# A change to a kernel

A Trainium2 kernel in raw Bass. Each change is traced through the code before it is run; then its result is given, and at the end why.

## The inputs

From the reference program:

~~~python
kernel_name = 'mk_seq_preln_d1_jaxref_r8_865fb7'
~~~

The reference program's inputs, by name, type and shape:

~~~text
L0_attn_hidden_states: float32 [8, 256, 256]
L0_attn_wq: float32 [2048, 256]
L0_attn_wk: float32 [512, 256]
L0_attn_wv: float32 [512, 256]
L0_attn_wo: float32 [256, 2048]
L0_attn_wq_s: float32 [2048, 256]
L0_attn_wk_s: float32 [512, 256]
L0_attn_wv_s: float32 [512, 256]
L0_attn_wo_s: float32 [256, 2048]
L0_ffn_gate_kernel: float32 [256, 8]
L0_ffn_w0_kernel: float32 [8, 256, 512]
L0_ffn_w1_kernel: float32 [8, 256, 512]
L0_ffn_wo_kernel: float32 [8, 512, 256]
~~~

## The kernel

This version passes the check below. Parts that the changes do not touch are left out, as marked.

~~~python
from contextlib import ExitStack
import numpy as np
import concourse.bass as bass
import concourse.mybir as mybir
F32 = mybir.dt.float32
F32R = mybir.dt.float32r
BF16 = mybir.dt.bfloat16
I32 = mybir.dt.int32
U32 = mybir.dt.uint32
ALU = mybir.AluOpType
ACT = mybir.ActivationFunctionType
AX = mybir.AxisListType
P = 128
BATCH, SEQ, EMB = 8, 256, 256
HEADS, KV_HEADS, HD = 32, 8, 64
GROUP = HEADS // KV_HEADS
KT = EMB // P
TT = SEQ // P
TILES = BATCH * TT
TOKENS = BATCH * SEQ
# ... lines 21 to 27 left out
EXPERTS, MLP = 8, 512
MT = MLP // P
BLOCKS = TOKENS * 2 // P + EXPERTS - 1
ROW = EMB + 2
RSQRT_MAGIC = 1597463007.0
SILU = ACT.Silu
RING = 3
WI, WO = 2 * KT * MLP, MT * EMB
HALF_WI = WI // 2
# ... lines 37 to 49 left out
KEPT_FIRST = len(KEPT) - KEPT_LAST
def full_blocks(experts):
    return -(-experts * (FIRST_TILES * P * 2 // EXPERTS - (P - 1)) // P)
EARLY_BLOCKS = full_blocks(EXPERTS)
LATE_BLOCKS = BLOCKS - EARLY_BLOCKS
THREE_FROM = 15
# ... lines 56 to 58 left out
def shape_constants():
# ... lines 60 to 66 left out
    ident = np.eye(P, dtype=np.float32)
    before = (q < k).astype(np.float32)
# ... lines 69 to 72 left out
    earlier = np.tril(np.ones((EXPERTS, EXPERTS), np.float32), -1).reshape(-1)
# ... lines 74 to 80 left out
def attention(nc, ctx, sems, t, r, rt):
    def sb(name, shape, dt=F32):
        return ctx.enter_context(nc.sbuf_tensor(name, shape, dt))
    def sem(name):
        return sems.enter_context(nc.semaphore(name))
    raw, ident, x_bank = r["raw"], r["ident"], r["x_bank"]
# ... lines 87 to 97 left out
    xT_hi = sb("xT_hi", [P, 2, KT, SEQ], F32R)
    xT_lo = sb("xT_lo", [P, 2, KT, SEQ], F32R)
# ... lines 100 to 108 left out
    def kept(kind, i):
        n = KEPT.index((kind, i))
        held, at = (w, n) if n < KEPT_FIRST else (w_last, n - KEPT_FIRST)
        return held[:, at, 0, :], held[:, at, 1, :]
    stats, moments, rstd, newton = r["stats"], r["moments"], r["rstd"], r["newton"]
    neg_max, sums, inv_sums = r["neg_max"], r["sums"], r["inv_sums"]
# ... lines 115 to 117 left out
    def bank(name):
        return ctx.enter_context(nc.psum_tensor(name, [P, 512], F32))
# ... lines 120 to 135 left out
    xT_lo_done = sem("xT_lo_done")
# ... lines 137 to 142 left out
    s_ps = sem("s_ps")
# ... lines 144 to 153 left out
    TURNS = BATCH * KV_HEADS
    LAST = BATCH - 1
# ... lines 156 to 163 left out
    def prepares(b, g):
        return turn_of(b, g) + 2 < TURNS
# ... lines 166 to 181 left out
    def sync(sp):
        def load_piece(i):
            if i >= SLOTS:
                sp.wait_ge(w_split, i - SLOTS + 1)
            sp.dma_start(raw[:, i % SLOTS, :], t["w_attn"][:, i, :]).then_inc(raw_in[i % SLOTS], 16)
        def move_q(m, s, first=False):
            sp.wait_ge(q_rotated, m + 1)
            if not first:
                sp.wait_ge(s_ps, (m - 1) * GROUP)
            for odd in range(2):
                for a in range(2):
                    at = odd * HD + a * 32
                    sp.dma_start(qT[at:at + 32, s, :, :], rotated[odd:P:2, s, a, :]).then_inc(q_in[s], 16)
        def move_k(b, half):
            sp.wait_ge(k_rotated, 2 * b + half + 1)
            if b > 0:
                sp.wait_ge(s_ps, (b * KV_HEADS + half * HALF + HALF - KV_HEADS) * GROUP)
            for a in range(2):
                for copy in range(2):
                    at = copy * HD + a * 32
                    sp.dma_start(kT[at:at + 32, half, :, :], k_cos[:, a, :]).then_inc(k_in[half], 16)
# ... lines 203 to 221 left out
        def preload(g):
            if g == 5:
                sp.wait_ge(r["order_done"], 1)
                sp.wait_ge(q_ps, LAST * KV_HEADS + 4)
                rt["load_slot"](sp, 0)
                sp.wait_ge(k_ps, 2 * BATCH)
                sp.wait_ge(v_ps, 2 * BATCH)
                rt["load_slot"](sp, 1)
            if g == 6:
                rt["store_weights"](sp, 0)
                sp.wait_ge(q_rotated, TURNS)
                for i in range(2):
                    sp.wait_ge(q_in[i], 64 * (TURNS // 2))
                rt["load_w_out"](sp, 0)
# ... lines 236 to 248 stand in the diff
                         x_all[:, b * TT:(b + 1) * TT, :]).then_inc(r["out_started"], 16)
        x_dram = t["x"].rearrange("b (t p) e -> p (b t) e", p=P)
        sp.dma_start(x_all[:, 0:TT, :], x_dram[:, 0:TT, :]).then_inc(x_first_in, 16)
        sp.dma_start(ident[:, :], t["ident"]).then_inc(r["ident_in"], 16)
        load_piece(0)
# ... lines 254 to 258 left out
        move_q(0, 0, True)
        load_piece(SLOTS)
        load_piece(SLOTS + 1)
        move_q(1, 1, True)
        for i in range(SLOTS + 2, SLOTS + EARLY):
# ... lines 264 to 273 stand in the diff
        rt["load_slot"](sp, 6)
        sp.wait_ge(y_added, BATCH)
        sp.dma_start(t["out"][LAST].rearrange("(t p) e -> p t e", p=P),
                     x_all[:, LAST * TT:TILES, :]).then_inc(r["out_last"], 16)
        rt["store_last_rows"](sp)
        rt["load_slot"](sp, 7)
        sp.wait_ge(r["out_last"], 16)
        rt["load_w_out"](sp, 7)
        rt["store_weights"](sp, 1)
    def tensor(pe):
        def x_transposes(b):
            pe.wait_ge(xn_done, b + 1)
            for k in range(KT):
                for tt in range(TT):
                    mm = nc.tensor.transpose(x_bank[:, (k * TT + tt) * P:(k * TT + tt + 1) * P],
                                             xn[:, tt, k * P:(k + 1) * P], ident[:, :])
            mm.then_inc(xT_ps, 1)
        def columns(b, hi, lo, a):
            n = 0
            for k in range(KT):
                at = k * 2 * P + a * P
                for x, part in ((xT_hi, hi), (xT_lo, hi), (xT_hi, lo)):
                    mm = nc.tensor.matmul(x_bank[:, a * SEQ:(a + 1) * SEQ], part[:, at:at + P], x[:, b % 2, k, :],
                                          start=(n == 0), stop=(n == 3 * KT - 1))
                    n += 1
            return mm
# ... lines 300 to 303 left out
        def project_q(b, g, first=0, end=12, bank=x_bank):
            hi, lo = kept("q", g)
            if first == 0:
                weights_split(b, "q", g)
                if g == 0:
                    pe.wait_ge(xT_lo_done, b + 1)
            parts = ((xT_hi, hi), (xT_lo, hi), (xT_hi, lo))
            for i in range(first, end):
                a, k, (x, part) = i // 6, i // 3 % KT, parts[i % 3]
                at = k * 2 * P + a * P
                mm = nc.tensor.matmul(bank[:, a * SEQ:(a + 1) * SEQ], part[:, at:at + P], x[:, b % 2, k, :],
                                      start=(i % 6 == 0), stop=(i % 6 == 5))
            if end == 12:
                mm.then_inc(q_ps, 1)
        def project_k(b, half):
            hi, lo = weights_split(b, "k", half)
            if half == 0:
                pe.wait_ge(xT_lo_done, b + 1)
            for a in range(2):
                mm = columns(b, hi, lo, a)
            mm.then_inc(k_ps, 1)
        def project_v(b, half):
            hi, lo = weights_split(b, "v", half)
            for tt in range(TT):
                n = 0
                for k in range(KT):
                    for x, part in ((xT_hi, hi), (xT_lo, hi), (xT_hi, lo)):
                        mm = nc.tensor.matmul(x_bank[:, tt * SEQ:(tt + 1) * SEQ], x[:, b % 2, k, tt * P:(tt + 1) * P],
                                              part[:, k * 2 * P:(k + 1) * 2 * P],
                                              start=(n == 0), stop=(n == 3 * KT - 1))
                        n += 1
            mm.then_inc(v_ps, 1)
        def bank_read(b, g):
            what, of, half = projects(b, g)
            if what == "x":
                pe.wait_ge(xT_lo_done, of + 1)
# ... lines 340 to 349 left out
            else:
                pe.wait_ge(q_parts, min(turn_of(b, g) + 3, TURNS))
# ... lines 352 to 382 left out
        def scores(b, g):
# ... lines 384 to 387 left out
            for pair in range(PAIRS):
                if n > 0:
                    pe.wait_ge(s_read, (n - 1) * GROUP + 2 * pair + 2)
                for tt in range(TT):
                    for odd in range(2):
                        rows = slice(odd * HD, odd * HD + HD)
                        mm = nc.tensor.matmul(s_bank[2 * pair + odd][:, tt * SEQ:tt * SEQ + (tt + 1) * P],
                                              qT[rows, g % 2, pair, tt * P:(tt + 1) * P],
                                              kT[rows, g // HALF, g % HALF, 0:(tt + 1) * P], start=True, stop=True)
                mm.then_inc(s_ps, 2)
        def prob_transposes(b, g, h):
# ... lines 399 to 402 left out
            for at in range(0, 3 * P, P):
                mm = nc.tensor.transpose(p_bank[:, at:at + P], probs[:, h, at:at + P], ident[:, :])
            mm.then_inc(pT_ps, 1)
        def values(b, g):
            n = turn_of(b, g)
            pe.wait_ge(pT_done, n * GROUP + GROUP)
# ... lines 409 to 412 left out
            for pair in range(PAIRS):
                for kt in range(TT):
                    for odd in range(2):
# ... lines 416 to 418 left out
                        if kt == 0:
                            mm = nc.tensor.matmul(o_bank[rows, pair * SEQ:(pair + 1) * SEQ], v, pT[:, n % 2, h, 0:2 * P],
                                                  start=(pair == 0), stop=False, skip_group_check=True)
                        else:
                            mm = nc.tensor.matmul(o_bank[rows, pair * SEQ + P:(pair + 1) * SEQ], v,
                                                  pT[:, n % 2, h, 2 * P:3 * P], start=False, stop=True,
                                                  skip_group_check=True)
            mm.then_inc(o_ps, 1)
        def output(b, g, first=0, end=12):
            hi, lo = kept("o", g)
            if first == 0:
                weights_split(b, "o", g)
                pe.wait_ge(o_lo_done, turn_of(b, g) + 1)
                if g == 0 and b > 0:
                    pe.wait_ge(y_added, b)
            parts = ((oT_hi, hi), (oT_lo, hi), (oT_hi, lo))
            for i in range(first, end):
                tt, pair, (o, part) = i // 6, i // 3 % PAIRS, parts[i % 3]
                mm = nc.tensor.matmul(y_bank[:, tt * EMB:(tt + 1) * EMB], o[:, pair, tt * P:(tt + 1) * P],
                                      part[:, pair * EMB:(pair + 1) * EMB],
                                      start=(g == 0 and i == 0), stop=(g == KV_HEADS - 1 and i % 6 == 5),
                                      skip_group_check=True)
            if g == KV_HEADS - 1 and end == 12:
                mm.then_inc(y_ps, 1)
        def turn(b, g):
# ... lines 444 to 454 left out
            if past(b, g, 2):
                output(*back(b, g, 2), 0, 12 if whole else 4)
            if past(b, g, 1):
                prob_transposes(*back(b, g, 1), 3)
            if past(b, g, 2) and not whole:
                output(*back(b, g, 2), 4, 12)
            other_projection(b, g)
            prob_transposes(b, g, 0)
        def keep_busy(n):
            for i in range(n):
                nc.tensor.matmul(s_bank[0][:, 0:P], ident[:, :], ident[:, :], start=True, stop=True)
        pe.wait_ge(r["ident_in"], 16)
        keep_busy(9)
        x_transposes(0)
        keep_busy(7)
        project_k(0, 0)
        project_q(0, 0, bank=y_bank)
        project_q(0, 1, bank=o_bank)
# ... lines 473 to 476 left out
        output(LAST, KV_HEADS - 2)
        prob_transposes(LAST, KV_HEADS - 1, 3)
        values(LAST, KV_HEADS - 1)
        def last_output():
            output(LAST, KV_HEADS - 1)
        return last_output
    def scalar(act):
        def x_hi(b):
            act.wait_ge(xT_ps, b + 1)
            nc.scalar.copy(xT_hi[:, b % 2, :, :],
                           x_bank[:, :].rearrange("p (k q) -> p k q", k=KT)).then_inc(xT_hi_done, 1)
        def copy_v(b, half):
# ... lines 489 to 491 left out
            nc.scalar.copy(v_all[:, :, half * HALF * HD:(half + 1) * HALF * HD],
                           x_bank[:, :].rearrange("p (t c) -> p t c", t=TT)).then_inc(v_done, 1)
        def exponentials(b, g, h):
            i = turn_of(b, g) * GROUP + h
            act.wait_ge(s_read, i + 1)
            if i >= GROUP:
                act.wait_ge(probs_done, i - GROUP + 1)
            nc.scalar.activation(exps[:, h, 0:P], masked[:, h, 0:P], ACT.Exp, bias=neg_max[:, h, 0:1], scale=-1.0,
                                 accum_out=sums[:, h, 0:1])
            nc.scalar.activation(exps[:, h, P:3 * P], masked[:, h, P:3 * P], ACT.Exp, bias=neg_max[:, h, 1:2],
                                 scale=-1.0, accum_out=sums[:, h, 1:2]).then_inc(exp_done, 1)
        def copy_probs(b, g, h):
            n = turn_of(b, g)
            act.wait_ge(pT_ps, n * GROUP + h + 1)
            nc.scalar.copy(pT[:, n % 2, h, :], p_bank[:, 0:3 * P]).then_inc(pT_done, 1)
        def out_hi(b, g):
            act.wait_ge(o_ps, turn_of(b, g) + 1)
            nc.scalar.copy(oT_hi[:, :, :], o_bank[:, :].rearrange("p (pair q) -> p pair q", pair=PAIRS)).then_inc(o_hi_done, 1)
        def split_w(i):
            act.wait_ge(raw_in[i % SLOTS], 16 * (i // SLOTS + 1))
            nc.scalar.copy(kept(*PIECES_ATTN[i])[0], raw[:, i % SLOTS, :]).then_inc(w_hi_done, 1)
# ... lines 513 to 515 left out
        def turn(b, g):
# ... lines 517 to 537 left out
            if (b, g) == (LAST, 3):
                rt["gap_exp"](act, 0)
            if (b, g) == (LAST, 7):
                rt["lane_codes_scaled"](act, 0)
            exponentials(b, g, 2)
            exponentials(b, g, 3)
# ... lines 544 to 551 stand in the diff
                for copy in range(2):
                    at = copy * HD + a * 32
                    act.dma_start(kT[at:at + 32, 0, :, :], k_cos[:, a, :]).then_inc(k_in[0], 16)
        split_w(0)
        split_w(1)
        x_hi(0)
        split_w(2)
        split_w(3)
        move_first_keys()
        split_w(4)
        batches(turn)
        out_hi(LAST, KV_HEADS - 2)
        copy_probs(LAST, KV_HEADS - 1, 1)
        copy_probs(LAST, KV_HEADS - 1, 2)
# ... lines 566 to 571 stand in the diff
            chain[0] += 1
            ins.then_inc(step, 1)
            dve.wait_ge(step, chain[0])
        def normalise(b, first=False):
            if not first:
                dve.wait_ge(xT_ps, b)
            for tt in range(TT):
                at = bass.ds(b * TT + tt, 1)
                ins = nc.vector.tensor_scalar(xn[:, tt, :], x_all[:, at, :].rearrange("p o e -> p (o e)"),
                                              moments[:, at, 0:1].rearrange("p o e -> p (o e)"), rstd[:, at],
                                              ALU.subtract, ALU.mult)
            ins.then_inc(xn_done, 1)
        def x_lo(b):
            dve.wait_ge(xT_hi_done, b + 1)
            nc.vector.tensor_tensor(xT_lo[:, b % 2, :, :], x_bank[:, :].rearrange("p (k q) -> p k q", k=KT),
                                    xT_hi[:, b % 2, :, :].bitcast(F32), ALU.subtract).then_inc(xT_lo_done, 1)
        def rope_q(m, first=False, bank=x_bank):
# ... lines 589 to 592 left out
            nc.vector.tensor_tensor(by_cos[:, :, :], halves, cos, ALU.mult)
            nc.vector.tensor_tensor(by_sin[:, :, :], halves[:, ::-1, :], sin, ALU.mult).then_inc(q_parts, 1)
        def rope_k(b, half):
# ... lines 596 to 601 left out
            nc.vector.tensor_tensor(k_cos[:, :, :], halves, cos, ALU.mult)
            nc.vector.tensor_tensor(k_sin[:, :, :], halves[:, ::-1, :], sin, ALU.mult).then_inc(k_parts, 1)
        def maxima(b, g, h):
            i = turn_of(b, g) * GROUP + h
            dve.wait_ge(s_ps, 2 * (i // 2) + 2)
            if i >= GROUP:
                dve.wait_ge(exp_done, i - GROUP + 1)
# ... lines 609 to 613 left out
        def inverses(b, g, h):
            dve.wait_ge(exp_done, turn_of(b, g) * GROUP + h + 1)
            nc.vector.reciprocal(inv_sums[:, h, :], sums[:, h, :]).then_inc(inv_done, 1)
# ... lines 617 to 620 left out
        def add_out(b):
            dve.wait_ge(y_ps, b + 1)
            xs = x_all[:, bass.ds(b * TT, TT), :]
            nc.vector.tensor_tensor(xs, xs, y_bank[:, :].rearrange("p (t e) -> p t e", t=TT), ALU.add).then_inc(y_added, 1)
        def split_w(i):
            dve.wait_ge(w_hi_done, i + 1)
            hi, lo = kept(*PIECES_ATTN[i])
            nc.vector.tensor_tensor(lo, raw[:, i % SLOTS, :], hi.bitcast(F32), ALU.subtract).then_inc(w_split, 1)
# ... lines 629 to 631 left out
        def turn(b, g):
# ... lines 633 to 635 left out
            if past(b, g, 1):
                what, of, half = projects(*back(b, g, 1))
                if what == "x":
                    x_lo(of)
# ... lines 640 to 700 left out
        def routing_last(g, slot):
# ... lines 702 to 705 left out
                rt["mark_hot"](dve, 1, 0)
                rt["find_best"](dve, 1, 1)
            if (g, slot) == (0, 3):
                rt["find_code"](dve, 1, 1)
                rt["mark_hot"](dve, 1, 1)
            if (g, slot) == (1, 1):
# ... lines 712 to 720 stand in the diff
            if (g, slot) == (3, 2):
                rt["order_places"](dve)
            if (g, slot) == (3, 3):
                rt["order_list"](dve)
            if (g, slot) == (4, 0):
# ... lines 726 to 760 left out
        def moments_start(a, b):
# ... lines 762 to 767 left out
            wait_own(nc.vector.tensor_scalar(y.bitcast(I32), w.bitcast(I32), -1.0, RSQRT_MAGIC, ALU.mult, ALU.add))
        def newton_steps(a, b, first, end):
            v, y, w = newton[:, 0, a:b], newton[:, 1, a:b], newton[:, 2, a:b]
            for i in range(first, end):
                wait_own(nc.vector.scalar_tensor_tensor(out=w, in0=y, scalar=-0.5, in1=y, op0=ALU.mult, op1=ALU.mult))
                wait_own(nc.vector.tensor_tensor(w, w, v, ALU.mult))
                wait_own(nc.vector.scalar_tensor_tensor(out=rstd[:, a:b] if i == 2 else y, in0=w, scalar=1.5, in1=y,
                                                        op0=ALU.add, op1=ALU.mult))
# ... lines 776 to 783 left out
        x_lo(0)
# ... lines 785 to 812 left out
    def gpsimd(pool):
# ... lines 814 to 821 left out
        def divide(b, g, h):
            i = turn_of(b, g) * GROUP + h
            pool.wait_ge(inv_done, i + 1)
            if i >= GROUP:
                pool.wait_ge(pT_ps, i - GROUP + 1)
            pool.sem_inc(pool_passed, 1)
            nc.gpsimd.tensor_scalar(probs[:, h, 0:P], exps[:, h, 0:P], inv_sums[:, h, 0:1], 1.0, ALU.mult, ALU.mult)
            nc.gpsimd.tensor_scalar(probs[:, h, P:3 * P], exps[:, h, P:3 * P], inv_sums[:, h, 1:2], 1.0,
                                    ALU.mult, ALU.mult).then_inc(probs_done, 1)
# ... lines 831 to 848 left out
def route(nc, ctx, ctx_shared, t, r):
    def sb(name, shape, dt=F32):
        return ctx.enter_context(nc.sbuf_tensor(name, shape, dt))
    def sem(name):
        return ctx.enter_context(nc.semaphore(name))
    def shared(name, shape, dt):
        return ctx_shared.enter_context(nc.sbuf_tensor(name, shape, dt))
    TE = TILES * EXPERTS
# ... lines 857 to 859 left out
    LAST = BATCH - 1
    at = 2 * TE + BLOCKS * EXPERTS
# ... lines 862 to 870 left out
    raw, x_bank, ident = r["raw"], r["x_bank"], r["ident"]
# ... lines 872 to 880 left out
    both = sb("both", [P, TILES, EXPERTS], BF16)
# ... lines 882 to 914 left out
    xn_done = r["xn2_done"] = sem("xn2_done")
# ... lines 916 to 938 left out
    w_out_in = r["w_out_in"] = [sem(f"w_out{e}_in") for e in range(EXPERTS)]
    y_added, out_started = r["y_added"], r["out_started"]
# ... lines 941 to 944 left out
    def load_tables(sp):
        sp.wait_ge(r["w_split"], len(PIECES_ATTN))
        sp.dma_start(consts[:, :], t["route_consts"]).then_inc(tables_in, 16)
        sp.dma_start(raw[:, 2, 0:2 * P], t["squares"]).then_inc(tables_in, 16)
        sp.dma_start(gate[:, :, :], t["gate"].rearrange("p (k e) -> p k e", k=KT)).then_inc(tables_in, 16)
# ... lines 950 to 959 left out
    def load_slot(sp, place):
        expert = expert_at(sp, place)
        for half in range(2):
            cols = slice(half * HALF_WI, (half + 1) * HALF_WI)
            sp.dma_start(r["ew"][:, place, 1, cols].bitcast(F32),
                         t["w_in"][:, bass.ds(expert * WI + half * HALF_WI, HALF_WI)]).then_inc(slot_in[place][half], 16)
    def load_w_out(sp, place):
        expert = expert_at(sp, place)
        sp.dma_start(r["w_out"][:, place * WO:(place + 1) * WO],
                     t["w_out"][:, bass.ds(expert * WO, WO)]).then_inc(w_out_in[place], 16)
# ... lines 970 to 974 left out
    def transposes(pe, b):
        pe.wait_ge(xn_done, b + 1)
        for k in range(KT):
            for tile in range(TT):
                mm = nc.tensor.transpose(x_bank[:, (k * TT + tile) * P:(k * TT + tile + 1) * P],
                                         xn[:, tile, k * P:(k + 1) * P], ident[:, :])
        mm.then_inc(xT_ps, 1)
    def gate_logits(pe, b):
# ... lines 983 to 985 left out
        for tile in range(TT):
            for k in range(KT):
                mm = nc.tensor.matmul(x_bank[:, tile * EXPERTS:(tile + 1) * EXPERTS], xT[:, k, tile * P:(tile + 1) * P],
                                      gate[:, k, :], start=(k == 0), stop=(k == KT - 1))
        mm.then_inc(logits_ps, 1)
    def ranks(pe, bank, part):
# ... lines 992 to 998 left out
        mm = nc.tensor.matmul(bank[:, 0:end], before_16, both[:, tiles_of(part), :].rearrange("p t e -> p (t e)"),
                              start=False, stop=True, skip_group_check=True)
        mm.then_inc(ranks_ps, 1)
# ... lines 1002 to 1007 left out
    def pairs(pe, part):
        n = columns_of(part)[1]
        tiles = (FT, TILES)[part]
        bank = r["pair_bank"] if part else x_bank
        pe.wait_ge(lane_hot_done, (4, 8)[part])
        pe.wait_ge(block_lane_done, part + 1)
        for c in range(2):
            for tile in range(tiles):
                mm = nc.tensor.matmul(bank[:, 0:2 * n], lane_hot[:, c, tile, :], block_codes[:, c, tile, :, 0:n],
                                      start=(c == 0 and tile == 0), stop=(c == 1 and tile == tiles - 1))
        mm.then_inc(pairs_ps, 1)
    def copy_rows(act, b):
# ... lines 1020 to 1022 left out
        nc.scalar.copy(xT, x_bank[:, :].rearrange("p (k q) -> p k q", k=KT)).then_inc(xT_done, 1)
# ... lines 1024 to 1027 left out
    def slot_hi(act, e, half):
        act.wait_ge(slot_in[e][half], 16)
        cols = slice(half * HALF_WI, (half + 1) * HALF_WI)
        nc.scalar.copy(r["ew"][:, e, 0, cols], r["ew"][:, e, 1, cols].bitcast(F32)).then_inc(slot_hi_done[e], 1)
# ... lines 1032 to 1050 left out
    def row_moments(dve, b):
# ... lines 1052 to 1057 left out
        wait_own(dve, nc.vector.tensor_scalar(y.bitcast(I32), w.bitcast(I32), -1.0, RSQRT_MAGIC, ALU.mult, ALU.add))
    def row_newton(dve, first, end):
        v, y, w = newton[:, 0, :], newton[:, 1, :], newton[:, 2, :]
        for i in range(first, end):
            wait_own(dve, nc.vector.scalar_tensor_tensor(out=w, in0=y, scalar=-0.5, in1=y, op0=ALU.mult, op1=ALU.mult))
            wait_own(dve, nc.vector.tensor_tensor(w, w, v, ALU.mult))
            wait_own(dve, nc.vector.scalar_tensor_tensor(out=y, in0=w, scalar=1.5, in1=y, op0=ALU.add, op1=ALU.mult))
# ... lines 1065 to 1089 left out
    def find_code(dve, step, c):
# ... lines 1091 to 1093 left out
        wait_own(dve, nc.vector.tensor_tensor(same, same, rev[:, tiles, :], ALU.mult))
# ... lines 1095 to 1103 left out
    def choice_weights(dve, part):
# ... lines 1105 to 1108 left out
        nc.vector.tensor_tensor(r["weights"][:, tiles, 1], gap[:, tiles], r["weights"][:, tiles, 0],
                                ALU.mult).then_inc(weights_done, 1)
# ... lines 1111 to 1118 left out
    def count_order(dve):
# ... lines 1120 to 1123 left out
        wait_own(dve, nc.vector.tensor_tensor(pairwise[:, :, :], pairwise[:, :, :], experts_before, ALU.mult))
# ... lines 1125 to 1134 left out
    def sum_ahead(dve, counted):
        wait_own(dve, nc.vector.tensor_tensor(pairwise[:, :, :], ahead[:, :, :], line(counted, EXPERTS), ALU.mult))
# ... lines 1137 to 1144 left out
    def early_ends(dve):
        wait_own(dve, nc.vector.tensor_scalar(early_blocks[:, :], blocks_ahead[:, :], -1.0, float(EARLY_BLOCKS), ALU.mult,
# ... lines 1147 to 1149 left out
        wait_own(dve, nc.vector.tensor_scalar(early_end[:, :], early_blocks[:, :], float(P), None, ALU.mult))
# ... lines 1151 to 1181 left out
    def group_codes(dve, part, c):
        n = columns_of(part)[1]
        count = (FT, TILES)[part]
        nc.vector.tensor_tensor(block_codes[:, c, 0:count, 0, 0:n], block_codes[:, c, 0:count, 1, 0:n],
                                spread(groups[:, c * TILES:c * TILES + count], n), ALU.mult).then_inc(block_hot_done, 1)
# ... lines 1187 to 1201 left out
    def late_starts(dve):
        bank = r["rank_bank"]
# ... lines 1204 to 1210 left out
        wait_own(dve, nc.vector.tensor_scalar(start_row[:, :], blocks_ahead[:, :], float(EARLY_BLOCKS), float(P), ALU.add,
                                              ALU.mult))
# ... lines 1213 to 1215 left out
    def late_places(dve):
        n = TILES - FT
        nc.vector.tensor_tensor(place[:, 0:FT, :], first_ranks_of, line(shift[:, 0, :], FT), ALU.add)
        wait_own(dve, nc.vector.tensor_tensor(place[:, FT:TILES, :],
                                              r["rank_bank"][:, 0:n * EXPERTS].rearrange("p (t e) -> p t e", e=EXPERTS),
                                              line(counts[:, :], n), ALU.add))
        wait_own(dve, nc.vector.scalar_tensor_tensor(out=place[:, 0:FT, :], in0=not_early, scalar=-BEYOND,
                                                     in1=place[:, 0:FT, :], op0=ALU.mult, op1=ALU.add))
    def read_pairs(dve, part):
        first, n = columns_of(part)
        to = slice(first, first + n)
        dve.wait_ge(pairs_ps, part + 1)
        pair_bank = r["pair_bank"] if part else x_bank
        pair, token, spare = pair_of[:, 0, to], pair_of[:, 1, to], pair_of[:, 2, to]
        from_token = r["from_token"][:, to]
        wait_own(dve, nc.vector.tensor_scalar(pair, pair_bank[:, 0:n], float(P), None, ALU.mult))
        wait_own(dve, nc.vector.tensor_tensor(pair, pair, pair_bank[:, n:2 * n], ALU.add))
# ... lines 1233 to 1237 left out
    def read_choices(dve, part):
        first, n = columns_of(part)
        to = slice(first, first + n)
        pair, token, spare = pair_of[:, 0, to], pair_of[:, 1, to], pair_of[:, 2, to]
        dve.wait_ge(pairs_done, part + 1)
        nc.vector.tensor_scalar(spare, pair, float(P), float(TOKENS), ALU.is_lt, ALU.mult)
# ... lines 1244 to 1246 left out
    def slot_lo(dve, e, half):
        dve.wait_ge(slot_hi_done[e], half + 1)
        cols = slice(half * HALF_WI, (half + 1) * HALF_WI)
        nc.vector.tensor_tensor(r["ew"][:, e, 1, cols], r["ew"][:, e, 1, cols].bitcast(F32),
                                r["ew"][:, e, 0, cols].bitcast(F32), ALU.subtract).then_inc(slot_split, 1)
# ... lines 1252 to 1258 left out
    return dict(load_tables=load_tables, store_rows=store_rows, store_last_rows=store_last_rows, load_slot=load_slot,
                load_w_out=load_w_out, transposes=transposes, gate_logits=gate_logits, first_ranks=first_ranks,
# ... lines 1261 to 1271 left out
def experts(nc, ctx, sems, t, r, rt):
    def sb(name, shape, dt=F32):
        return ctx.enter_context(nc.sbuf_tensor(name, shape, dt))
    def sem(name):
        return sems.enter_context(nc.semaphore(name))
    second_hi = sb("second_hi", [P, WO], F32R)
    second_lo = sb("second_lo", [P, WO], F32R)
    gT_hi = sb("gT_hi", [P, MLP], F32R)
    gT_lo = sb("gT_lo", [P, MLP], F32R)
    sb("unused", [P, 192])
    ew = r["ew"] = sb("experts_w", [P, EXPERTS, 2, WI], F32R)
    xs = sb("xs", [P, RING, ROW])
    xT_hi = sb("xsT_hi", [P, RING, KT * P], F32R)
    xT_lo = sb("xsT_lo", [P, RING, KT * P], F32R)
    y = sb("y", [P, RING, EMB])
    w_out = r["w_out"] = sb("experts_w_out", [P, EXPERTS * WO])
    w = ew[:, :, :, :].rearrange("p e two c -> p (e two c)")
    both_weights, weight = r["both_weights"], r["weight"]
    ident = r["ident"]
    gT, act_h, gated = r["gT"][:, :], r["raw"][:, 2, :], r["raw"][:, 3, :]
    def bank(name):
# ... lines 1293 to 1299 stand in the diff
    weight_done = sem("weight_done")
    h0_ps = sem("h0_ps")
    h1_ps = sem("h1_ps")
    silu_done = sem("silu_done")
    gated_done = sem("gated_done")
    gT_ps = sem("gT_ps")
    gT_done = sem("gT_done")
    gT_lo_done = sem("gT_lo_done")
    second_hi_done = sem("second_hi_done")
    second_lo_done = sem("second_lo_done")
    yb_ps = sem("yb_ps")
    y_done = sem("y_done")
# ... lines 1312 to 1317 stand in the diff
    def sync(sp):
        for p in range(RING):
            sp.wait_ge(y_out[p], 16 * BLOCKS // RING)
    def tensor(pe, attention_output):
        def x_transposes(j):
            pe.wait_ge(xs_in[j % RING], 16 * (j // RING + 1))
            if j > 0:
                pe.wait_ge(xT_lo_done, j)
            for k in range(KT):
                mm = nc.tensor.transpose(tx[:, k * P:(k + 1) * P], xs[:, j % RING, k * P:(k + 1) * P], ident[:, :])
            mm.then_inc(xT_ps, 1)
        def first_weights(expert, part, c):
            return w[:, bass.ds(expert * 2 * WI + part * WI + c * MLP, MLP)]
        def first_addresses(expert, n):
            for c in (2 * n, 2 * n + 1):
                pe.lower_ap(first_weights(expert, c % 2, c // 2))
        def hidden(j, expert, which, between):
            ps, done = ((h0, h0_ps), (h1, h1_ps))[which]
            n = 0
            for k in range(KT):
                for x, part in ((xT_hi, 0), (xT_hi, 1), (xT_lo, 0)):
                    mm = nc.tensor.matmul(ps[:, :], x[:, j % RING, k * P:(k + 1) * P],
                                          first_weights(expert, part, which * KT + k),
                                          start=(n == 0), stop=(n == 3 * KT - 1))
                    between(n)
                    n += 1
            mm.then_inc(done, 1)
        def g_transposes(j):
            pe.wait_ge(gated_done, j + 1)
            if j > THREE_FROM:
                pe.wait_ge(gT_lo_done, j - THREE_FROM)
            for k in range(MT):
# ... lines 1350 to 1366 stand in the diff
            pe.wait_ge(y_done, j)
            n = 0
# ... lines 1369 to 1380 stand in the diff
                pe.wait_ge(r["slot_split"], 2 * newest_slot(j) + 2)
        def outputs_ready(j):
            for place in range(newest_slot(j - 1) + 1 if j > 0 else 0, newest_slot(j) + 1):
                pe.wait_ge(r["w_out_in"][place], 16)
        def owner(j):
            return pe.value_load(r["owners"][0:1, j:j + 1], min_val=0, max_val=EXPERTS - 1)
        x_transposes(0)
        attention_output()
        pe.wait_ge(xT_lo_done, 1)
        expert = owner(0)
        slots_ready(0)
        def nothing(n):
            return None
        hidden(0, expert, 0, nothing)
# ... lines 1395 to 1408 stand in the diff
            slots_ready(j)
# ... lines 1410 to 1420 stand in the diff
            if j == 1:
                rt["transposes"](pe, BATCH - 1)
            if j == 2:
                rt["gate_logits"](pe, BATCH - 1)
            if j == 5:
# ... lines 1426 to 1435 stand in the diff
            nc.scalar.copy(xT_hi[:, j % RING, :], tx[:, 0:KT * P]).then_inc(xT_hi_done, 1)
        def silu(j):
            act.wait_ge(h0_ps, j + 1)
# ... lines 1439 to 1449 stand in the diff
                act.wait_ge(rt["owners_late"], 1)
                for place in range(EXPERTS):
                    act.wait_ge(r["w_out_in"][place], 16)
            expert = act.value_load(r["owners"][0:1, j:j + 1], min_val=0, max_val=EXPERTS - 1)
            act.lower_ap(w_out[:, bass.ds(expert * WO, WO)])
            act.wait_ge(yb_ps, j)
            nc.scalar.copy(second_hi[:, :], w_out[:, bass.ds(expert * WO, WO)]).then_inc(second_hi_done, 1)
        def side_work(j):
# ... lines 1458 to 1460 left out
            if j == 6:
                rt["gap_exp"](act, 1)
            if j == 11:
                rt["lane_codes_scaled"](act, 1)
            half = split_half(j)
# ... lines 1466 to 1472 stand in the diff
                act.wait_ge(gated_done, j)
# ... lines 1474 to 1485 stand in the diff
            dve.wait_ge(h1_ps, j + 1)
# ... lines 1487 to 1492 stand in the diff
                dve.wait_ge(weight_done, j)
            if j >= RING:
                dve.wait_ge(y_done, j - RING + 1)
            dve.sem_inc(passed, 1)
            nc.vector.tensor_tensor_reduce(both_weights[:, :], xs[:, j % RING, EMB:ROW], r["choice"][:, j, :], 1.0, 0.0,
                                           ALU.mult, ALU.add, weight[:, j % RING:j % RING + 1]).then_inc(weight_done, 1)
            nc.vector.tensor_tensor(xT_lo[:, j % RING, :], tx[:, 0:KT * P], xT_hi[:, j % RING, :].bitcast(F32),
                                    ALU.subtract).then_inc(xT_lo_done, 1)
        def g_lo(j):
            dve.wait_ge(gT_done, j + 1)
            nc.vector.tensor_tensor(gT_lo[:, :], tg[:, :], gT_hi[:, :].bitcast(F32), ALU.subtract).then_inc(gT_lo_done, 1)
        def second_split_lo(j):
            expert = dve.value_load(r["owners"][0:1, j:j + 1], min_val=0, max_val=EXPERTS - 1)
            dve.lower_ap(w_out[:, bass.ds(expert * WO, WO)])
            dve.wait_ge(second_hi_done, j - THREE_FROM + 1)
            nc.vector.tensor_tensor(second_lo[:, :], w_out[:, bass.ds(expert * WO, WO)], second_hi[:, :].bitcast(F32),
                                    ALU.subtract).then_inc(second_lo_done, 1)
        def y_scale(j):
            dve.wait_ge(yb_ps, j + 1)
            dve.wait_ge(weight_done, j + 1)
# ... lines 1513 to 1519 stand in the diff
                rt["slot_lo"](dve, 1, 0)
                rt["slot_lo"](dve, 1, 1)
            half = split_half(j)
            if half:
                rt["slot_lo"](dve, *half)
# ... lines 1525 to 1555 left out
                rt["owners_of"](dve, 1)
            if j == 13:
                rt["read_pairs"](dve, 1)
                rt["read_choices"](dve, 1)
        x_lo(0)
        attention_add()
# ... lines 1562 to 1581 stand in the diff
                pool.wait_ge(xT_ps, j - RING + 1)
                pool.wait_ge(xT_lo_done, j - RING + 1)
            pool.indirect_dma_start(
                out=xs[:, j % RING, :], out_offset=None, in_=t["xn"][0:FIRST_TILES * P if j < EARLY_BLOCKS else TOKENS, :],
                in_offset=bass.IndirectOffsetOnAxis(ap=r["from_token"][:, j:j + 1], axis=0)).then_inc(xs_in[j % RING], 16)
        def scatter(j):
            pool.wait_ge(y_done, j + 1)
            if j > 0:
                pool.wait_ge(y_out[(j - 1) % RING], 16 * ((j - 1) // RING + 1))
            pool.indirect_dma_start(
                out=t["out"].rearrange("b s e -> (b s) e"),
                out_offset=bass.IndirectOffsetOnAxis(ap=r["to_token"][:, j:j + 1], axis=0),
                in_=y[:, j % RING, :], in_offset=None, bounds_check=TOKENS - 1, oob_is_err=False,
                compute_op=ALU.add).then_inc(y_out[j % RING], 16)
# ... lines 1596 to 1598 left out
        for half in range(2):
            pool.wait_ge(r["k_in"][half], 64 * BATCH)
        rt["gathers_ready"](pool, 0)
        for j in range(RING):
            gather(j)
        pool.wait_ge(r["out_started"], 16 * (BATCH - 1))
        for j in range(BLOCKS):
            if j + RING == EARLY_BLOCKS:
                rt["gathers_ready"](pool, 1)
            if j + RING < BLOCKS:
                gather(j + RING)
            if j == EARLY_BLOCKS:
# ... lines 1611 to 1613 left out
def program(nc, t):
    t = dict(t)
    t["xn"] = nc.dram_tensor("xn_rows", [TOKENS, ROW], F32).ap()
    with ExitStack() as outer:
        def sb(name, shape, dt=F32):
            return outer.enter_context(nc.sbuf_tensor(name, shape, dt))
        def sem(name):
            return outer.enter_context(nc.semaphore(name))
        r = {
            "raw": sb("raw", [P, SLOTS, PIECE_COLS]),
            "ident": sb("identity", [P, P]),
# ... lines 1625 to 1628 left out
            "neg_max": sb("neg_max", [P, GROUP, TT]),
            "sums": sb("sums", [P, GROUP, TT]),
            "inv_sums": sb("inv_sums", [P, GROUP, TT]),
            "to_token": sb("to_token", [P, BLOCKS], U32),
            "choice": sb("choice", [P, BLOCKS, 2]),
            "from_token": sb("from_token", [P, BLOCKS], U32),
            "weights": sb("choice_weights", [P, TILES, 2]),
            "owners": sb("owners", [P, BLOCKS], I32),
            "order": sb("order", [P, EXPERTS], I32),
            "both_weights": sb("both_weights", [P, 2]),
            "weight": sb("row_weight", [P, RING]),
            "x_bank": outer.enter_context(nc.psum_tensor("projected", [P, 512], F32)),
# ... lines 1641 to 1643 left out
            "out_started": sem("out_started"),
            "out_last": sem("out_last"),
        }
        with ExitStack() as ctx:
            rt = route(nc, outer, ctx, t, r)
            sems = outer.enter_context(ExitStack())
            at = attention(nc, ctx, sems, t, r, rt)
        with ExitStack() as ctx:
# ... lines 1652 to 1654 left out
            def _(sp):
                at["sync"](sp)
                ex["sync"](sp)
            @block.tensor
            def _(pe):
                ex["tensor"](pe, at["tensor"](pe))
            @block.scalar
            def _(act):
                at["scalar"](act)
                ex["scalar"](act)
            @block.vector
            def _(dve):
                ex["vector"](dve, at["vector"](dve))
            @block.gpsimd
            def _(pool):
                at["gpsimd"](pool)
                ex["gpsimd"](pool)
def laid_out(x, wq, wk, wv, wo, gate, w0, w1, w2):
# ... lines 1673 to 1678 left out
    attn, ident, route, squares = shape_constants()
# ... lines 1680 to 1699 left out
~~~

## The check

Each version is built for the chip and then run in the instruction-level simulator with its race detector on. The run must end, and the outputs must be finite and agree with the reference within bounds. A version can fail by a data race, a semaphore race, a deadlock, NaN or inf, wrong values, a read of memory that it has not written, or a refusal by the build. The simulator fills memory that was never written with NaN and refuses most reads of bytes that still belong to an earlier tile. The race detector takes semaphore waits and drains, with what follows from them, as order. Queue order serves between TensorE's matmuls and transposes, except in the row-tile case below; on another engine it does not order a compute instruction's write after an earlier compute instruction's read, whatever the distance. It also counts as data races, when nothing orders them, two engines on one PSUM bank and 32-partition quadrant, reads included; two matmuls from different row tiles of one tiling mode into one bank and quadrant; and two Pool instructions in which different Q7 cores both read or both write the same 16 partitions, the cores being counted from each operand's start partition. A wait on an engine's compute instruction covers its earlier compute instructions. Most reads of SBUF or PSUM bytes last written under another tensor's name are refused, padding included.

## Change 1, to the kernel above

~~~diff
--- before.py
+++ after.py
@@ -236,13 +236,6 @@
                 rt["load_w_out"](sp, 1)
                 sp.wait_ge(q_ps, TURNS)
                 rt["load_slot"](sp, 2)
-            if g == 7:
-                sp.wait_ge(s_ps, (TURNS - 1) * GROUP)
-                rt["load_slot"](sp, 3)
-                sp.wait_ge(r["out_started"], 16 * LAST)
-                sp.wait_ge(r["xn2_done"], LAST)
-                for i in (4, 5, 6):
-                    rt["load_w_out"](sp, i)
         def store_residual(b):
             sp.wait_ge(y_added, b + 1)
             sp.dma_start(t["out"][b].rearrange("(t p) e -> p t e", p=P),
@@ -264,10 +257,18 @@
             load_piece(i)
         batches(turn)
         sp.wait_ge(exp_done, TURNS * GROUP)
+        sp.wait_ge(s_ps, TURNS * GROUP)
+        sp.wait_ge(r["out_started"], 16 * LAST)
+        sp.wait_ge(r["xn2_done"], LAST)
+        for p in range(RING):
+            sp.wait_ge(r["xs_in"][p], 16)
+        rt["load_slot"](sp, 3)
         rt["load_w_out"](sp, 2)
         rt["load_w_out"](sp, 3)
         sp.wait_ge(pT_ps, TURNS * GROUP)
         rt["load_slot"](sp, 4)
+        for i in (4, 5, 6):
+            rt["load_w_out"](sp, i)
         sp.wait_ge(o_ps, TURNS)
         rt["load_slot"](sp, 5)
         sp.wait_ge(y_ps, BATCH)
@@ -544,8 +545,6 @@
             copy_probs(b, g, 0)
             if (b, g) == (LAST, 6):
                 rt["slot_hi"](act, 0, 0)
-            if (b, g) == (LAST, 7):
-                nc.scalar.activation(r["sums"][:, 0, 0:1], r["sums"][:, 0, 0:1], SILU)
         def move_first_keys():
             act.wait_ge(k_rotated, 1)
             for a in range(2):
@@ -566,6 +565,7 @@
         rt["slot_hi"](act, 0, 1)
         copy_probs(LAST, KV_HEADS - 1, 3)
         out_hi(LAST, KV_HEADS - 1)
+        nc.scalar.activation(r["sums"][:, 0, 0:1], r["sums"][:, 0, 0:1], SILU)
     def vector(dve):
         chain = [0]
         def wait_own(ins):
@@ -712,9 +712,9 @@
                 rt["both"](dve, 1)
             if (g, slot) == (2, 1):
                 rt["row_stats"](dve, LAST - 1)
-            if (g, slot) == (2, 2):
+            if (g, slot) == (2, 3):
                 rt["row_moments"](dve, LAST - 1)
-            if (g, slot) == (2, 3):
+            if (g, slot) == (3, 0):
                 rt["row_newton"](dve, 0, 1)
             if (g, slot) == (3, 1):
                 rt["count_order"](dve)
@@ -1293,7 +1293,7 @@
         return ctx.enter_context(nc.psum_tensor(name, [P, 512], F32))
     tx, h0, h1, tg, yb = bank("tx"), bank("h0"), bank("h1"), bank("tg"), bank("yb")
     r["rank_bank"], r["pair_bank"] = bank("ranks"), bank("pairs")
-    xs_in = [sem(f"xs_in{p}") for p in range(RING)]
+    xs_in = r["xs_in"] = [sem(f"xs_in{p}") for p in range(RING)]
     xT_ps = sem("xsT_ps")
     xT_hi_done = sem("xsT_hi_done")
     xT_lo_done = sem("xsT_lo_done")
@@ -1312,6 +1312,14 @@
     y_out = [sem(f"y_out{p}") for p in range(RING)]
     passed = sem("experts_passed")
     LAST = BLOCKS - 1
+    gT_ends = {LAST - 1: r["raw"][:, 0, :], LAST: r["raw"][:, 1, :]}
+    last_yb = r["rank_bank"]
+    def in_parts(j):
+        return THREE_FROM <= j < LAST - 1
+    def gT_of(j):
+        return gT_ends.get(j, gT)
+    def half_columns(half):
+        return slice(half * MLP // 2, (half + 1) * MLP // 2)
     def split_half(j):
         n = j - 1 if j < 6 else j - 2
         return (2 + n // 2, n % 2) if 1 <= j <= 13 and j != 6 else None
@@ -1350,17 +1358,17 @@
                 mm = nc.tensor.transpose(tg[:, k * P:(k + 1) * P], gated[:, k * P:(k + 1) * P], ident[:, :])
             mm.then_inc(gT_ps, 1)
         def output(j, expert):
-            if j >= THREE_FROM:
+            if in_parts(j):
                 output_parts(j)
                 return
             pe.wait_ge(gT_done, j + 1)
             if j > 0:
                 pe.wait_ge(y_done, j)
             for k in range(MT):
-                mm = nc.tensor.matmul(yb[:, 0:EMB], gT[:, k * P:(k + 1) * P], w_out[:, bass.ds(expert * WO + k * EMB, EMB)],
+                mm = nc.tensor.matmul(yb[:, 0:EMB], gT_of(j)[:, k * P:(k + 1) * P], w_out[:, bass.ds(expert * WO + k * EMB, EMB)],
                                       start=(k == 0), stop=(k == MT - 1))
             mm.then_inc(yb_ps, 1)
-        def output_parts(j, between=None):
+        def output_parts(j):
             i = j - THREE_FROM
             pe.wait_ge(gT_done, j + 1)
             pe.wait_ge(second_lo_done, i + 1)
@@ -1369,12 +1377,33 @@
             for g, part in ((gT_hi, second_hi), (gT_hi, second_lo), (gT_lo, second_hi)):
                 if n == 2 * MT:
                     pe.wait_ge(gT_lo_done, i + 1)
-                    if between:
-                        between()
                 for k in range(MT):
                     mm = nc.tensor.matmul(yb[:, 0:EMB], g[:, k * P:(k + 1) * P], part[:, k * EMB:(k + 1) * EMB],
                                           start=(n == 0), stop=(n == 3 * MT - 1))
                     n += 1
+            mm.then_inc(yb_ps, 1)
+        def last_block_ends(expert):
+            for half in range(2):
+                n = 0
+                for k in range(KT):
+                    for x, part in ((xT_hi, 0), (xT_hi, 1), (xT_lo, 0)):
+                        at = expert * 2 * WI + part * WI + (KT + k) * MLP + half * MLP // 2
+                        mm = nc.tensor.matmul(h1[:, half_columns(half)], x[:, LAST % RING, k * P:(k + 1) * P],
+                                              w[:, bass.ds(at, MLP // 2)], start=(n == 0), stop=(n == 3 * KT - 1))
+                        n += 1
+                mm.then_inc(h1_ps, 1)
+            pe.wait_ge(gT_done, LAST)
+            for half in range(2):
+                pe.wait_ge(gated_done, LAST + 1 + half)
+                for k in range(half * MT // 2, (half + 1) * MT // 2):
+                    mm = nc.tensor.transpose(tg[:, k * P:(k + 1) * P], gated[:, k * P:(k + 1) * P], ident[:, :])
+                mm.then_inc(gT_ps, 1)
+            for half in range(2):
+                pe.wait_ge(gT_done, LAST + 1 + half)
+                for k in range(half * MT // 2, (half + 1) * MT // 2):
+                    mm = nc.tensor.matmul(last_yb[:, 0:EMB], gT_of(LAST)[:, k * P:(k + 1) * P],
+                                          w_out[:, bass.ds(expert * WO + k * EMB, EMB)],
+                                          start=(k == 0), stop=(k == MT - 1))
             mm.then_inc(yb_ps, 1)
         def slots_ready(j):
             if j == 0 or newest_slot(j) > newest_slot(j - 1):
@@ -1395,14 +1424,14 @@
         x_transposes(1)
         hidden(0, expert, 1, nothing)
         following = owner(1)
-        for j in range(1, BLOCKS):
+        for j in range(1, LAST):
             last, expert = expert, following
             def next_owner(n):
                 nonlocal following
-                if n == 3 and j < LAST and j != EARLY_BLOCKS - 1:
+                if n == 3 and j != EARLY_BLOCKS - 1:
                     following = owner(j + 1)
             def next_addresses(n):
-                if n < 4 and j < LAST and j != EARLY_BLOCKS - 1:
+                if n < 4 and j != EARLY_BLOCKS - 1:
                     first_addresses(following, n)
             pe.wait_ge(xT_lo_done, j + 1)
             pe.wait_ge(gated_done, j)
@@ -1410,11 +1439,9 @@
             hidden(j, expert, 0, next_owner)
             g_transposes(j - 1)
             hidden(j, expert, 1, next_addresses)
-            if j < LAST:
-                x_transposes(j + 1)
+            x_transposes(j + 1)
             outputs_ready(j - 1)
-            if j < LAST:
-                output(j - 1, last)
+            output(j - 1, last)
             if j == EARLY_BLOCKS - 1:
                 pe.wait_ge(rt["owners_late"], 1)
                 following = owner(j + 1)
@@ -1426,10 +1453,13 @@
                 rt["last_ranks"](pe)
             if j == 12:
                 rt["pairs"](pe, 1)
-        def last_transposes():
-            g_transposes(LAST)
-        output_parts(LAST - 1, last_transposes)
-        output(LAST, expert)
+        last, expert = expert, following
+        g_transposes(LAST - 1)
+        pe.wait_ge(xT_lo_done, LAST + 1)
+        slots_ready(LAST)
+        hidden(LAST, expert, 0, nothing)
+        output(LAST - 1, last)
+        last_block_ends(expert)
     def scalar(act):
         def x_copy(j):
             act.wait_ge(xT_ps, j + 1)
@@ -1439,11 +1469,14 @@
             nc.scalar.activation(act_h, h0[:, :], SILU).then_inc(silu_done, 1)
         def g_copy(j):
             act.wait_ge(gT_ps, j + 1)
-            if j >= THREE_FROM:
+            if in_parts(j):
                 act.wait_ge(yb_ps, j)
                 nc.scalar.copy(gT_hi[:, :], tg[:, :]).then_inc(gT_done, 1)
                 return
-            nc.scalar.copy(gT, tg[:, :]).then_inc(gT_done, 1)
+            nc.scalar.copy(gT_of(j), tg[:, :]).then_inc(gT_done, 1)
+        def g_copy_half(half):
+            act.wait_ge(gT_ps, LAST + 1 + half)
+            nc.scalar.copy(gT_of(LAST)[:, half_columns(half)], tg[:, half_columns(half)]).then_inc(gT_done, 1)
         def second_split_hi(j):
             if j == THREE_FROM:
                 act.wait_ge(r["pairs_done"], 2)
@@ -1466,7 +1499,7 @@
             if half:
                 rt["slot_hi"](act, *half)
         x_copy(0)
-        for j in range(BLOCKS):
+        for j in range(LAST):
             if j == 2:
                 rt["copy_rows"](act, BATCH - 1)
             if j > 0:
@@ -1474,12 +1507,15 @@
             silu(j)
             if j > 0:
                 g_copy(j - 1)
-            if j < LAST:
-                x_copy(j + 1)
-            if j >= THREE_FROM:
+            x_copy(j + 1)
+            if in_parts(j):
                 second_split_hi(j)
             side_work(j)
-        g_copy(LAST)
+        g_copy(LAST - 1)
+        act.wait_ge(gated_done, LAST)
+        silu(LAST)
+        g_copy_half(0)
+        g_copy_half(1)
     def vector(dve, attention_add):
         def gate_rows(j):
             dve.wait_ge(silu_done, j + 1)
@@ -1487,6 +1523,13 @@
             if j > 0:
                 dve.wait_ge(gT_ps, j)
             nc.vector.tensor_tensor(gated, h1[:, :], act_h, ALU.mult).then_inc(gated_done, 1)
+        def gate_last_rows():
+            dve.wait_ge(silu_done, LAST + 1)
+            dve.wait_ge(gT_ps, LAST)
+            for half in range(2):
+                dve.wait_ge(h1_ps, LAST + 1 + half)
+                cols = half_columns(half)
+                nc.vector.tensor_tensor(gated[:, cols], h1[:, cols], act_h[:, cols], ALU.mult).then_inc(gated_done, 1)
         def x_lo(j):
             dve.wait_ge(xT_hi_done, j + 1)
             if j > 0:
@@ -1513,7 +1556,7 @@
             if j >= RING:
                 dve.wait_ge(y_out[j % RING], 16 * (j // RING))
             dve.sem_inc(passed, 1)
-            nc.vector.tensor_scalar(y[:, j % RING, :], yb[:, 0:EMB], weight[:, j % RING:j % RING + 1], None,
+            nc.vector.tensor_scalar(y[:, j % RING, :], (last_yb if j == LAST else yb)[:, 0:EMB], weight[:, j % RING:j % RING + 1], None,
                                     ALU.mult).then_inc(y_done, 1)
         def side_work(j):
             if j == 0:
@@ -1562,20 +1605,21 @@
         rt["row_stats"](dve, BATCH - 1)
         rt["row_moments"](dve, BATCH - 1)
         rt["row_newton"](dve, 0, 1)
+        x_lo(1)
         gate_rows(0)
-        x_lo(1)
         rt["row_newton"](dve, 1, 3)
         rt["row_normalise"](dve, BATCH - 1)
         for j in range(BLOCKS):
-            if j >= THREE_FROM:
+            if in_parts(j):
                 second_split_lo(j)
                 g_lo(j)
-            if j < LAST:
+            if j < LAST - 1:
                 gate_rows(j + 1)
-                if j < LAST - 1:
-                    x_lo(j + 2)
+                x_lo(j + 2)
             side_work(j)
             y_scale(j)
+            if j == LAST - 1:
+                gate_last_rows()
     def gpsimd(pool):
         def gather(j):
             if j >= RING:
~~~

### Trace

**Step 1. Hunks in order.**
- `sync`, preload g==7: removes waits `s_ps`, `out_started`, `xn2_done` and the loads of slot 3 and w_out 4, 5, 6.
- After `batches(turn)`: re-adds them with waits `s_ps` TURNS*GROUP, `out_started`, `xn2_done` and `xs_in[p]` >= 16.
- `scalar`: the SILU on `r["sums"][:,0,0:1]` moves from turn (LAST,7) to after the last `out_hi`.
- `routing_last`: `row_moments` moves to (2,3), `row_newton(0,1)` to (3,0).
- `experts`: publishes `r["xs_in"]`; adds `gT_ends` (raw slots 0, 1), `last_yb` (rank bank), `in_parts`, `half_columns`.
- PE: the loop ends at LAST-1; block 37 uses the plain output; block 38 is done in halves by `last_block_ends` (banks h1, tg, rank_bank; semaphores `h1_ps`, `gT_ps`, `yb_ps`).
- ACT: loop shortened, `g_copy_half` added. DVE: `gate_last_rows`, `last_yb` in `y_scale`, `x_lo(1)` ahead of `gate_rows(0)`.

Constants: BLOCKS = 2048*2/128 + 7 = 39, LAST = 38 in experts, RING = 3, THREE_FROM = 15; `in_parts` holds for 15..36.

**Step 2. Are the moved loads still covered?** Removed waits: `s_ps` (TURNS-1)*GROUP, `out_started` 16*LAST, `xn2_done` LAST (LAST = 7 in attention). All come back before `load_slot(sp, 3)`, `s_ps` at the stricter TURNS*GROUP; `mm.then_inc(s_ps, 2)` over two pairs gives 4 per turn, so 256 is reached. w_out 4..6 now also follow `pT_ps`. No load lost a wait.

**Step 3. Can the `xs_in` waits hang SP?** `r["xs_in"]` is assigned when `experts()` builds, and `sync` runs later in the block, so the key exists. Gathers 0..2 need `k_in` 64*BATCH and `gathers_ready(pool, 0)`. PE already ran `x_transposes(0)` before `attention_output()`, so gather 0 never depended on the final output. Loads 0..2 stay ahead. The body of `gathers_ready` is left out; whether it needs an SP store issued after this point is not printed, though the only printed later row store is `store_last_rows`, and early gathers read only `t["xn"][0:FIRST_TILES * P]`. As a semaphore question: gather 3 on `xs_in[0]` waits `xT_ps`, which follows PE's wait for 16, so only gather 0 can meet 16. No hang appears.

**Step 4. SILU on `sums`.** Does it overwrite a value DVE still needs? `inverses(LAST,7,0)` reads `sums`, then `inv_done`, `divide`, `probs_done`, the PE transposes and `pT_ps`; ACT waited that in `copy_probs` before the new place. Closed, both as write after read and as read after the accumulator write.

**Step 5. Routing moves.** `row_stats` (2,1), moments (2,3), newton (3,0) keep their order; (3,1) is `count_order`. The later newton slots sit in left-out lines after (4,0). Nothing printed comes out of order.

**Step 6. New buffers.** `raw` belongs to the outer stack, so its name stays valid. Slots 0 and 1 are written by ACT (`gT_of(37)`, `gT_of(38)`) before PE reads them, each behind `gT_done`. Columns: `act_h` is slot 2 of the same tensor and takes 512 columns, so slots 0 and 1 hold 512. Both operands of `output(37)` are F32. Earlier users of slots 0 and 1 in `route` are left out; any from routing lie many blocks back and are chained through `gated_done` and `gT_ps`. `rank_bank` was last needed by `late_places`, likewise far back.

**Step 7. Loop ends.** PE j=1: `x_transposes(2)`, `output(0)`. j=20: `output(19)` in parts. j=37: `hidden(37)`, `x_transposes(38)`, `output(36)` in parts; `following = owner(38)` was set at n == 3. After it: `g_transposes(37)` waits `gated_done` 38 and `gT_lo_done` 37-15 = 22, which is exactly the 22 `g_lo` calls (15..36). `hidden(38, ..., 0)` writes h0; `silu(37)` is covered by `gated_done` 38. `output(37)` waits `gT_done` 38, from ACT's `g_copy(LAST - 1)`, and `y_done` 37. `outputs_ready(37)` is gone, but ACT's `act.wait_ge(r["w_out_in"][place], 16)` for all eight at block 15 reaches PE through `second_hi_done` and `second_lo_done`. No cycle.

**Step 8. DVE start.** `x_lo(1)` waits `xT_hi_done` 2; ACT reaches `x_copy(1)` after `silu(0)`, which needs only `h0_ps` 1. PE issues `x_transposes(1)` before `hidden(0, ..., 1)`. Live.

**Step 9. Halves in h1.** `h1` is `[P, 512]` F32: 2 KiB, one bank over all four quadrants. PE runs half 0 into columns 0:256 and `mm.then_inc(h1_ps, 1)` makes 39; it goes straight to half 1 into columns 256:512 with no wait in between, making 40. DVE in `gate_last_rows` does `dve.wait_ge(h1_ps, LAST + 1 + half)`: 39 for half 0, then reads `h1[:, 0:256]`. Does anything order that read against PE's six half-1 matmuls? DVE's prior waits are `silu_done` 39, `gT_ps` 38 and, in `y_scale(37)`, `yb_ps` 38; all are met before half 1. PE's next wait, `gT_done` 38, comes after half 1 and follows from no DVE half-0 read. So a VectorE read and a TensorE write of one bank and quadrant are unordered. Disjoint columns do not help: the Trainium skill's PSUM page says engines must be kept apart by bank and quadrant, not by address, and that disjoint columns still collide. This is a finding.

**Step 10. Halves in tg.** PE transposes half 0, `gT_ps` 39, then waits `gated_done` 40, which DVE gives without regard to ACT, and transposes half 1. ACT's `g_copy_half(0)` waits only `gT_ps` 39 and reads `tg[:, 0:256]`. Same bank, unordered: a second conflict of the same kind.

**Step 11. Remaining parts.** `last_yb` takes one accumulation group: k 0..3 with start at 0 and stop at 3, `yb_ps` 39, read by `y_scale(38)`. The second half's `start` in h1 clears bits only after half 0 has finished accumulating, so the values stay right. Semaphore counts: `gated_done` 40, `gT_done` 40, `h1_ps` 40, each matched by its waits.

**Step 12. Forecast.** The values would come out right and no cycle shows. The h1 read against the half-1 matmuls is met first, then the tg copy; no wait orders either, and the check counts a shared bank and quadrant as a data race. The unseen `gathers_ready` leaves a small deadlock chance. A data race is expected.

Verdict before the run: it fails with a data race (chance of passing: 5 in 100).

### Result

The version failed with a data race.

~~~text
PsumBankConflict: PSUM bank conflict (core 0): DVE READ(h1) and the earlier PE WRITE(h1) both use PSUM bank 3, partitions 0-31, and nothing orders them: the earlier instruction is PE instruction #4930 and engine DVE is only synchronized with PE instructions through #4924.
Prior Instruction I-9993 :  PE Matmult out=[dt.float32@h1_set+256:[[512, 128], [1, 256]]] in=[dt.float32r@experts_w_set:R[PE_tmp_9983][[32768, 128], [1, 256]], dt.float32r@xsT_lo_set+640:[[768, 128], [1, 128]]] start_tensor_calc=False stop_tensor_calc=True tile_size=(128, 128) tile_position=(0, 0)  update:S[h1_ps]++1
Current Instruction I-16534 : DVE TensorTensor wait:S[h1_ps]>=39 out=[dt.float32@raw_set+1536:[[2048, 128], [1, 256]]] in=[dt.float32@h1_set:[[512, 128], [1, 256]], dt.float32@raw_set+1024:[[2048, 128], [1, 256]]] op=AluOpType.mult  update:S[gated_done]++1
~~~

## Trying a fix

Step 9 found this: I-16534 reads `h1` after `h1_ps` 39, while I-9993 writes columns 256:512 of bank 3. Step 10's `tg` slip is its twin. Each second half needs its own bank, which keeps the overlap: `pair_bank` for `h1` and `tx` for `tg`, both idle by then.

~~~diff
--- before.py
+++ after.py
@@ -1315,4 +1315,6 @@
     gT_ends = {LAST - 1: r["raw"][:, 0, :], LAST: r["raw"][:, 1, :]}
     last_yb = r["rank_bank"]
+    last_h1 = (h1, r["pair_bank"])
+    last_tg = (tg, tx)
     def in_parts(j):
         return THREE_FROM <= j < LAST - 1
@@ -1389,5 +1391,5 @@
                     for x, part in ((xT_hi, 0), (xT_hi, 1), (xT_lo, 0)):
                         at = expert * 2 * WI + part * WI + (KT + k) * MLP + half * MLP // 2
-                        mm = nc.tensor.matmul(h1[:, half_columns(half)], x[:, LAST % RING, k * P:(k + 1) * P],
+                        mm = nc.tensor.matmul(last_h1[half][:, half_columns(half)], x[:, LAST % RING, k * P:(k + 1) * P],
                                               w[:, bass.ds(at, MLP // 2)], start=(n == 0), stop=(n == 3 * KT - 1))
                         n += 1
@@ -1397,5 +1399,5 @@
                 pe.wait_ge(gated_done, LAST + 1 + half)
                 for k in range(half * MT // 2, (half + 1) * MT // 2):
-                    mm = nc.tensor.transpose(tg[:, k * P:(k + 1) * P], gated[:, k * P:(k + 1) * P], ident[:, :])
+                    mm = nc.tensor.transpose(last_tg[half][:, k * P:(k + 1) * P], gated[:, k * P:(k + 1) * P], ident[:, :])
                 mm.then_inc(gT_ps, 1)
             for half in range(2):
@@ -1477,5 +1479,5 @@
         def g_copy_half(half):
             act.wait_ge(gT_ps, LAST + 1 + half)
-            nc.scalar.copy(gT_of(LAST)[:, half_columns(half)], tg[:, half_columns(half)]).then_inc(gT_done, 1)
+            nc.scalar.copy(gT_of(LAST)[:, half_columns(half)], last_tg[half][:, half_columns(half)]).then_inc(gT_done, 1)
         def second_split_hi(j):
             if j == THREE_FROM:
@@ -1530,5 +1532,5 @@
                 dve.wait_ge(h1_ps, LAST + 1 + half)
                 cols = half_columns(half)
-                nc.vector.tensor_tensor(gated[:, cols], h1[:, cols], act_h[:, cols], ALU.mult).then_inc(gated_done, 1)
+                nc.vector.tensor_tensor(gated[:, cols], last_h1[half][:, cols], act_h[:, cols], ALU.mult).then_inc(gated_done, 1)
         def x_lo(j):
             dve.wait_ge(xT_hi_done, j + 1)
~~~

Each half now has its own bank, so the early reads share none with the second-half writes. PE's wait for `xT_lo_done` 39 covers the reads of `tx` for block 38 and DVE's `read_pairs` at j = 13. No semaphore count or PSUM total changes. The remaining risk is a second fault behind the first, such as a left-out user of `raw` slots 0 and 1 or of `pair_bank`; that is the smaller weight. Chance of passing: 84 in 100.

The patched version passed the check.

The run confirms that with `last_h1` and `last_tg` the version passes; the patched version was not run on a chip. The patch cures both conflicts, keeps the halves and their overlap, and adds no wait. "Each second half needs its own bank" is too strong: a PE wait for the first half's read would also order them, but give up the overlap. That `pair_bank` is idle rests partly on left-out lines. The `tg` part was not tested alone.

## Why change 1 failed

The deciding rule is printed in the check and in the Trainium skill's PSUM page: different engines are kept apart by bank and 32-partition quadrant, so disjoint columns do not help. In the kernel before the change, `pe.wait_ge(gated_done, j)` stood before the next `hidden(j, expert, 1, ...)`.

The fault can show on a chip too, if the two accesses overlap in time (not run): that page measures `PSUM_COLLISION`, status 1004, for disjoint columns as well, and says that colliding readers mostly get wrong data.

The trace in hindsight. Step 9 decided it and holds. Step 10's `tg` conflict follows from the code in the same way; the message does not name it, and the patched version mends it along with `h1`, so no run showed it alone.

The counts of 22 `g_lo` calls, and 40 for `h1_ps`, `gated_done` and `gT_done`, recount correctly.

Steps 3, 5 and 6 rested partly on left-out lines: `gathers_ready`, the later newton slots, and the earlier users of `raw` and `rank_bank`. The patched version leaves those lines alone and passes, which settles these doubts for the simulator only.

To carry over. When a PSUM result is split into halves so that a reader can start early, check that the halves lie in different banks or different 32-partition quadrants, or that the second half's matmuls wait for the first half's read; disjoint columns of one bank and quadrant are not enough.
